# Sparse masked graph attention and neighbour aggregation, with a dense path

A Trainium2 kernel in Tile, and a series of changes to it. Each change is traced through the code, then its result is given.

`sparse_part` cuts the rows into 22 blocks and gathers each row's listed neighbours, up to the counts in `SLOTS` and `HUB_SLOTS`. `y_block` multiplies blocks of x on the tensor engine and stores y rows in DRAM, while `attend`, `attend_one` and `attend_shares` fetch neighbour rows by indirect DMA from the GpSimd queue, mostly into the nine `g` slots, and build softmax-weighted sums `r` piece by piece. Each sum is turned on the tensor engine through `tr` tiles in PSUM, multiplied by the value weights alone ("v") or in pairs ("p"), normalised and scattered to `x1_d`, whose rows the second layer sums again. The lists `steps` and `jobs` fix the order of the code. Tracked dependencies order the engines, and each tag hands a slot on once the last reader of its tile is done.

## The inputs

The reference program's inputs, by name, type and shape:

~~~text
x: float32 [2708, 1024]
adj: float32 [2708, 2708]
L0_gnn_W_q: float32 [1024, 1024]
L0_gnn_b_q: float32 [1024]
L0_gnn_W_k: float32 [1024, 1024]
L0_gnn_b_k: float32 [1024]
L0_gnn_W_v: float32 [1024, 1024]
L0_gnn_b_v: float32 [1024]
L1_gnn_weight: float32 [1024, 1024]
L1_gnn_bias: float32 [1024]
~~~

## The kernel

This version passes the check below. Parts that the changes do not touch are left out, as marked.

~~~python
import math
from contextlib import ExitStack
import concourse.bass as bass
import concourse.tile as tile
from concourse import mybir
from concourse._compat import with_exitstack
from concourse.masks import make_identity
F32 = mybir.dt.float32
BF16 = mybir.dt.bfloat16
I32 = mybir.dt.int32
U16 = mybir.dt.uint16
U8 = mybir.dt.uint8
AF = mybir.ActivationFunctionType
ALU = mybir.AluOpType
AX = mybir.AxisListType
PSUM = bass.MemoryType.PSUM
DRAM = bass.MemoryType.DRAM
P = 128
EPS = 1e-5
MASKED = -10000.0
FAR = 1.0e30
HALF = 512
HUB = 32
HUB_SLOTS = 11
HUB_KEYS = 80
FAMILY = 8
SLOTS = [15, 11, 8, 6, 5, 4, 3, 2] + [13, 5, 4, 4, 3, 3, 3, 2, 2, 2, 1, 1, 1, 0]
ALONE = [8]
MIXED = [7]
PIECE = 6
KEYS = 24
RANGES = 6
CLASSES = list(range(1, 14)) + [15, 17, 20, 24]
EARLY = 15
G1 = 9
RB = 3
REC = 28
ROW, DEG, OFF = 24, 25, 26
@with_exitstack
def kernel_body(
    ctx: ExitStack,
    tc: tile.TileContext,
    x: bass.AP,
    xT: bass.AP,
    adj: bass.AP,
    adjT: bass.AP,
# ... lines 47 to 59 left out
def sparse_part(ctx, tc, x, xT, adj, wqT, wkT, wvT, bq, bk, bv, w1, b1, out):
    nc = tc.nc
    N, D = x.shape
    DC = D // P
    NH = D // HALF
    scale = 1.0 / math.sqrt(D)
    NB = (N + P - 1) // P
    assert NB == len(SLOTS)
    rows = [min(P, N - b * P) for b in range(NB)]
    NBP = NB * P
    G = P // HUB
    GW = N // G
    assert GW * G == N
    KW = HUB_KEYS + HUB_SLOTS + 5
    J0 = SLOTS[0]
    YW = D + 4
    URGENT = 2000
    last = [b for b in range(NB) if SLOTS[b] == 0]
    single = [b for b in range(NB) if SLOTS[b] == 1]
    dram = ctx.enter_context(tc.tile_pool(name="scratch", bufs=1, space=DRAM))
    y_ds = [dram.tile([n, YW], F32, name=f"y{f}_d") for f, n in enumerate((FAMILY * P, N - FAMILY * P))]
    x1_d = dram.tile([N, D], F32, name="x1_d")
    tab_ds = [dram.tile([n, REC], I32, name=f"tab{f}_d") for f, n in enumerate((FAMILY * P, NBP - FAMILY * P))]
    keys_d = dram.tile([P * KW, 1], F32, name="keys_d")
    flags = ctx.enter_context(tc.tile_pool(name="flags", bufs=1))
    flag = flags.tile([1, 1], I32, name="flag")
    es = ExitStack()
    with es:
        const = es.enter_context(tc.tile_pool(name="const", bufs=1))
        stat = es.enter_context(tc.tile_pool(name="stat", bufs=4))
        wm_pool = tc.alloc_tile_pool(name="wm", bufs=1, side="right", reuse_waits="tile")
        wv_pool = tc.alloc_tile_pool(name="wv", bufs=1, side="right", reuse_waits="tile")
        wk_pool = tc.alloc_tile_pool(name="wk", bufs=1, side="right")
        p_o = es.enter_context(tc.tile_pool(name="p_o", bufs=4, space=PSUM))
        p_tr = es.enter_context(tc.tile_pool(name="p_tr", bufs=3, space=PSUM))
        p_mm = es.enter_context(tc.tile_pool(name="p_mm", bufs=1, space=PSUM))
        lists = tc.alloc_tile_pool(name="lists", bufs=1)
        la = tc.alloc_tile_pool(name="la", bufs=3)
        wb = tc.alloc_tile_pool(name="wb", bufs=1)
        def load_rows(dst, src, r0, n, queue=nc.sync):
            m = n // 16 * 16
            queue.dma_start(out=dst[:m], in_=src[r0:r0 + m])
            if m < n:
                queue.dma_start(out=dst[m:n], in_=src[r0 + m:r0 + n])
        bq_sb = const.tile([P, DC], F32, name="bq_sb")
        bk_sb = const.tile([P, DC], F32, name="bk_sb")
        nc.sync.dma_start(out=bq_sb, in_=bq)
        nc.sync.dma_start(out=bk_sb, in_=bk)
        wq_i = [wm_pool.tile([P, 2, D], F32, name=f"wq_i{q}", tag=f"m{q}") for q in range(4)]
        wk_i = wk_pool.tile([P, DC, D], F32, name="wk_i")
# ... lines 110 to 114 left out
        ident = const.tile([P, P], F32, name="ident")
        make_identity(nc, ident)
        ones = const.tile([P, P], F32, name="ones")
        nc.vector.memset(ones, 1.0)
        eps = const.tile([P, 1], F32, name="eps")
        nc.vector.memset(eps, EPS)
        xbT = const.tile([P, DC], F32, name="xbT")
        tabs = const.tile([P, NB, REC], I32, name="tabs")
        degs = const.tile([P, NB], F32, name="degs")
        valid = const.tile([P, NB, max(SLOTS[1:])], F32, name="valid")
        less = const.tile([P, NB, max(SLOTS[1:])], F32, name="less")
        tab0 = const.tile([P, REC], I32, name="tab0")
        valid0 = const.tile([P, J0], F32, name="valid0")
        less0 = const.tile([P, J0], F32, name="less0")
        slot0 = {b: sum(SLOTS[:b]) for b in range(NB)}
        slot0["hub"] = sum(SLOTS)
        scores = const.tile([P, sum(SLOTS) + HUB_SLOTS], F32, name="scores")
        nms = const.tile([P, NB], F32, name="nms")
        nc.vector.memset(nms, 0.0)
        u_col = const.tile([P, DC], F32, name="u_col")
        y_col = const.tile([P, DC], F32, name="y_col")
        bqk = const.tile([P, 1], F32, name="bqk")
        iota = lists.tile([P, N], U16, name="iota")
        nc.gpsimd.iota(iota, pattern=[[1, N]], base=1, channel_multiplier=0,
                       allow_small_or_imprecise_dtypes=True)
        own_i = lists.tile([P, NB], I32, name="own_i")
        nc.gpsimd.iota(own_i, pattern=[[P, NB]], base=0, channel_multiplier=1)
        own = lists.tile([P, NB], F32, name="own")
        places_i = lists.tile([P, max(SLOTS)], I32, name="places_i")
        nc.gpsimd.iota(places_i, pattern=[[1, max(SLOTS)]], base=0, channel_multiplier=0)
        places = const.tile([P, max(SLOTS)], F32, name="places")
        nc.vector.tensor_copy(places, places_i)
        lower = const.tile([P, P], F32, name="lower")
# ... lines 148 to 150 left out
        def bcast_rows(dst, col):
            for g in range(DC // 4):
                tr = p_tr.tile([P, 4, P], F32, name="tr")
                for k in range(4):
                    c = g * 4 + k
                    nc.tensor.transpose(tr[:, k, :], col[:, c:c + 1].to_broadcast([P, P]), ident)
                nc.scalar.copy(dst[:, g * HALF:(g + 1) * HALF], tr.rearrange("p a b -> p (a b)"))
        junk = lists.tile([P, N], U8, name="junk")
        cnt = lists.tile([P, NB], F32, name="cnt")
        neg = lists.tile([P, NB], F32, name="neg")
        keys = lists.tile([P, NB, KEYS], F32, name="keys")
# ... lines 162 to 166 left out
        def load_adj():
            b = len(loaded)
            if b < NB:
                a = la.tile([P, N], F32, name="a")
                load_rows(a, adj, b * P, rows[b])
                loaded.append(a)
        listed = [0]
        def list_columns():
# ... lines 175 to 180 left out
            few = lists.tile([P, 8 * (len(cuts) - 1)], F32, name="few", bufs=2)
# ... lines 182 to 188 left out
        b_bc = la.tile([P, N], F32, name="a")
# ... lines 190 to 192 left out
        wq_o = [wv_pool.tile([P, DC, 2 * P], F32, name=f"wq_o{q}", tag=f"v{q}") for q in range(4)]
        wk_o = wb.tile([P, DC, D], F32, name="wk_o")
        def flip_w(dst, src):
            n = 0
            for c in range(DC):
                for g in range(DC // 4):
                    tr = p_tr.tile([P, 4, P], F32, name="tr")
# ... lines 200 to 215 left out
        for c in range(DC):
            nc.vector.scalar_tensor_tensor(junk[:, D:2 * D], wk_i[:, c, :], 1.0, bq_bc, op0=ALU.mult,
                                           op1=ALU.mult, accum_out=y_col[:, c:c + 1])
        nc.vector.scalar_tensor_tensor(junk[:, :DC], bq_sb, scale, bk_sb, op0=ALU.mult,
                                       op1=ALU.mult, accum_out=bqk)
        wk_pool.release()
        xa = tc.alloc_tile_pool(name="xa", bufs=2, side="right", reuse_waits="tile")
        xs = xa.tile([P, DC, NB], F32, name="xs", bufs=1)
        junka = xa.tile([P, P], F32, name="junka", bufs=1)
        xts = []
        def load_x():
            b = len(xts)
            if b == NB:
                return
            r0, n = b * P, rows[b]
            xt = xa.tile([P, DC, P], F32, name="xt", bufs=3)
            if n < P:
                nc.gpsimd.memset(xt, 0.0)
            nc.sync.dma_start(out=xt[:, :, :n], in_=xT[:, r0:r0 + n].rearrange("(c p) n -> p c n", p=P))
            xts.append(xt)
        load_adj()
        load_x()
        load_x()
        load_x()
        yos = [xa.tile([P, YW], F32, name=f"yo{k}", bufs=1) for k in range(2)]
        def y_block(b):
            r0, n = b * P, rows[b]
            xt = xts[b]
            if b == NB - 1:
# ... lines 245 to 249 left out
            if b == NB - 1:
                assert n <= HUB
                po = p_o.tile([P, HALF], F32, name="po")
# ... lines 253 to 265 left out
            for h in range(NH):
                k0, k1 = h * HALF, (h + 1) * HALF
                po = p_o.tile([P, HALF], F32, name="po")
# ... lines 269 to 272 left out
                with tc.high_priority(URGENT):
                    nc.vector.tensor_add(yo[:n, k0:k1], po[:n], y_bc[:n, k0:k1])
            products.append(put)
            if b < NB - 1:
                column_sums(b, firsts)
            load_x()
            nc.sync.dma_start(out=y_d[o0:o0 + n, :D], in_=yo[:n, :D])
        def column_sums(b, behind=None):
            for c in range(DC):
                put = nc.scalar.activation(junka, xts[b][:, c, :], AF.Copy, accum_out=xs[:, c, b:b + 1])
                if behind is not None and c % 2 == 0:
                    follow(put, behind[c // 2])
        def follow(later, earlier, same=False):
            kind = mybir.DependencyClass.NoSync if same else mybir.DependencyClass.Sync
            tc.add_manual_dep(later.ins, earlier.ins.name, mybir.DependencyInfo(kind, mybir.DependencyReason.DATA),
                              reason="an engine's queue shall not stand still for a transfer")
        def gather_at(src, at, n, dst, op=ALU.bypass):
            nc.gpsimd.indirect_dma_start(out=dst[:n], out_offset=None, in_=src,
                                         in_offset=bass.IndirectOffsetOnAxis(ap=at, axis=0), compute_op=op)
            return dst
        def gather_slot(src, at, n, dst):
            nc.gpsimd.indirect_dma_start(out=dst[:n], out_offset=None, in_=src,
                                         in_offset=bass.IndirectOffsetOnAxis(ap=at, axis=0),
                                         bounds_check=N - 1, oob_is_err=False)
            return dst
        tab_h = const.tile([P, HUB_SLOTS], I32, name="tab_h")
        valid_h = const.tile([P, HUB_SLOTS], F32, name="valid_h")
        less_h = const.tile([P, HUB_SLOTS], F32, name="less_h")
        rec_h = const.tile([P, REC], I32, name="rec_h")
        to_h = const.tile([P, HUB], F32, name="to_h")
        to_0 = const.tile([P, P - HUB], F32, name="to_0")
        far_h = const.tile([P, P], F32, name="far_h")
        far_0 = const.tile([P, P], F32, name="far_0")
        top2 = const.tile([P, 2], F32, name="top2")
        bad = const.tile([P, 1], F32, name="bad")
        def far_from(alike, far):
            nc.vector.tensor_scalar(far, alike, -FAR, FAR, op0=ALU.mult, op1=ALU.add)
        def deal_hub():
            tmp = lists
            a0 = tmp.tile([P, GW], F32, name="a0")
            def small(name, n=1, dt=F32):
                return tmp.tile([P, n], dt, name=name)
# ... lines 315 to 337 left out
            num_k = tmp.tile([P, GW], U16, name="num_k")
# ... lines 339 to 357 left out
            mm = p_mm.tile([P, HALF], F32, name="mm")
# ... lines 359 to 369 left out
            mm = p_mm.tile([P, HALF], F32, name="mm")
# ... lines 371 to 405 left out
            tr = p_tr.tile([P, 4, P], F32, name="tr")
# ... lines 407 to 425 left out
        NK = len(CLASSES) + 2
        families = [(0, FAMILY), (FAMILY, NB - FAMILY)]
        deg = lists.tile([P, NB], F32, name="deg")
        hot_f = [lists.tile([P, NK * nb], F32, name=f"hot{f}") for f, (b0, nb) in enumerate(families)]
        def by_class(t, nb):
            return t.rearrange("p (k b) -> p k b", b=nb)
        def quarters_of(name):
            return [[wv_pool.tile([P, DC // 2, HALF], F32, name=f"{name}{i}{j}", tag=f"v{2 * i + j}") for j in range(2)]
                    for i in range(2)]
        def sort_begin(f):
            b0, nb = families[f]
            bs = slice(b0, b0 + nb)
            got = lists.tile([P, nb, KEYS], F32, name=f"got{f}")
            nc.vector.tensor_scalar(got, keys[:, bs, :], 0.0, None, op0=ALU.is_gt)
            capn = lists.tile([P, nb], F32, name=f"capn{f}")
# ... lines 441 to 445 left out
            past = lists.tile([P, nb], F32, name=f"past{f}")
            nc.vector.tensor_scalar(past, own[:, bs], float(N), float(NK - 2), op0=ALU.is_ge, op1=ALU.add)
            kk = lists.tile([P, nb], F32, name=f"kk{f}")
# ... lines 449 to 454 left out
        def sort_end(f):
            b0, nb = families[f]
            bs, NKB = slice(b0, b0 + nb), NK * nb
            before = p_mm.tile([P, HALF], F32, name="mm")
            nc.tensor.matmul(before[:, :NKB], lower, hot_f[f], start=True, stop=True)
            total = p_tr.tile([P, 4, P], F32, name="tr").rearrange("p a b -> p (a b)")
            nc.tensor.matmul(total[:, :NKB], ones, hot_f[f], start=True, stop=True)
            one_row = lists.tile([P, NKB], F32, name=f"one_row{f}")
            nc.vector.memset(one_row, 1.0)
            upto = lists.tile([P, NKB], F32, name=f"upto{f}")
# ... lines 465 to 468 left out
            pos = lists.tile([P, nb], F32, name=f"pos{f}")
            nc.vector.tensor_reduce(pos, by_class(upto, nb).rearrange("p k b -> p b k"), AX.X, ALU.add)
            pos_i = lists.tile([P, nb], I32, name=f"pos_i{f}")
            nc.vector.tensor_copy(pos_i, pos)
            rec = lists.tile([P, nb, REC], I32, name=f"rec{f}")
            nc.vector.memset(rec[:, :, ROW:], 0)
            fill = lists.tile([P, nb, ROW], F32, name=f"fill{f}")
# ... lines 476 to 492 left out
        def masks(ok, less_, d):
            shape = list(ok.shape)
            of = [places[:, :shape[-1]], d.to_broadcast(shape)] if len(shape) == 2 else \
                [places[:, :shape[2]].unsqueeze(1).to_broadcast(shape), d.unsqueeze(2).to_broadcast(shape)]
            put = nc.vector.tensor_tensor(ok, *of, op=ALU.is_lt)
            nc.vector.tensor_scalar(less_, ok, FAR, -FAR, op0=ALU.mult, op1=ALU.add)
            return put
        def records_back(f, behind=None):
            b0, nb = families[f]
            bs, js = slice(b0, b0 + nb), slice(0, max(SLOTS[max(b0, 1):b0 + nb]))
            if f == 0:
                deg0 = lists.tile([P, 1], F32, name="deg0")
# ... lines 505 to 510 left out
        m_sb = [wm_pool.tile([P, 2, YW], F32, name=f"m_sb{q}", tag=f"m{q}") for q in range(4)]
# ... lines 512 to 515 left out
        for i in range(DC):
            for h in range(NH):
                hs = slice(h * HALF, (h + 1) * HALF)
                po = p_o.tile([P, HALF], F32, name="po")
# ... lines 520 to 531 left out
        y_bc = xa.tile([P, YW], F32, name="y_bc", bufs=1)
        bcast_rows(y_bc, y_col)
        u_bc = xa.tile([P, D], F32, name="u_bc", bufs=1)
        bcast_rows(u_bc, u_col)
        mm = p_mm.tile([P, HALF], F32, name="mm")
# ... lines 537 to 564 left out
        hp = es.enter_context(tc.tile_pool(name="hub", bufs=1, reuse_waits="tile"))
        wp = es.enter_context(tc.tile_pool(name="work", bufs=2, reuse_waits="tile"))
        gp = es.enter_context(tc.tile_pool(name="g0", bufs=G1, reuse_waits="tile"))
        bias_bc = hp.tile([P, D], F32, name="bias_bc", tag="bias")
        part = hp.tile([P, D], F32, name="part")
        junkv = hp.tile([P, D], U8, name="junkv")
        junks = hp.tile([P, D], U8, name="junks")
        def g_tile():
            return gp.tile([P, D], F32, name="g", tag="g")
# ... lines 574 to 576 left out
        c_all = stat.tile([P, NB - 1, YW - D], F32, name="c_all", bufs=1)
        nc.vector.memset(c_all, 0.0)
        def row_constants(f):
            b0, end = families[f][0], min(sum(families[f]), NB - 1)
            for b in range(b0, end):
                xg = g_tile()
                nc.sync.dma_start(out=xg, in_=x[b * P:(b + 1) * P])
                nc.vector.scalar_tensor_tensor(junkv, xg, 1.0, u_bc, op0=ALU.mult, op1=ALU.mult, accum_out=c_all[:, b, 0:1])
            put = nc.vector.tensor_scalar(c_all[:, b0:end, 0], c_all[:, b0:end, 0], y_bc[:, D:D + 1], None, op0=ALU.add)
            nc.sync.dma_start(out=y_ds[f][:(end - b0) * P, D:].rearrange("(b p) e -> p b e", p=P), in_=c_all[:, b0:end])
            return put
        put = row_constants(0)
        records_back(1, put)
        def gather(src, b, word, n):
            return gather_slot(src, tabs[:n, b, word:word + 1], n, g_tile())
        def gather_x(src, b):
            xr = wp.tile([P, D], F32, name="xr", bufs=3)
            return gather_at(src, tabs[:rows[b], b, ROW:ROW + 1], rows[b], xr)
        def gather_y(b):
            yg = wp.tile([P, YW], F32, name="yg")
            return gather_at(y_ds[b >= FAMILY][:, :], tabs[:rows[b], b, OFF:OFF + 1], rows[b], yg)
        def scatter(dst, b, n, src, group):
            put = nc.gpsimd.indirect_dma_start(
                out=dst, out_offset=bass.IndirectOffsetOnAxis(ap=tabs[:n, b, ROW:ROW + 1], axis=0),
                in_=src[:n], in_offset=None)
            tc.declare_no_dep(put.ins, group=group, reason="disjoint rows: a row's number is in one record")
            tc.add_to_no_dep_group(group, put.ins)
        def flip(r, rT=None):
            rT = wp.tile([P, DC, P], F32, name="rT") if rT is None else rT
            for g in range(DC // 4):
                tr = p_tr.tile([P, 4, P], F32, name="tr")
                for k in range(4):
                    c = g * 4 + k
                    nc.tensor.transpose(tr[:, k, :], r[:, c * P:(c + 1) * P], ident)
                nc.scalar.copy(rT[:, g * 4:g * 4 + 4, :], tr)
            return rT
        def flip_shares(shares, rT=None):
            rT = wp.tile([P, DC, P], F32, name="rT") if rT is None else rT
            for g in range(DC // 4):
                tr = p_tr.tile([P, 4, P], F32, name="tr")
                for k in range(4):
                    c, at = g * 4 + k, 0
                    for r, to in shares:
                        n = to.shape[1]
                        nc.tensor.matmul(tr[:, k, at:at + n], r[:, c * P:(c + 1) * P], to, start=True, stop=True)
                        at += n
                nc.scalar.copy(rT[:, g * 4:g * 4 + 4, :], tr)
            return rT
        def project(rT, w):
            po = []
            for h in range(NH):
                acc = p_o.tile([P, HALF], F32, name="po")
                for c in range(DC):
                    put = nc.tensor.matmul(acc, rT[:, c, :], w[c // 4][h][:, c % 4, :],
                                           start=(c == 0), stop=(c == DC - 1))
                po.append(acc)
            products.append(put)
            return po
        def project_mean(rT, w):
            acc = p_o.tile([P, HALF], F32, name="po")
# ... lines 637 to 642 left out
            quarters = hp.tile([P, D // G], F32, name="quarters")
            nc.scalar.copy(quarters, acc[:, :D // G])
            po = []
            for h in range(NH):
                acc = p_o.tile([P, HALF], F32, name="po")
# ... lines 648 to 654 left out
        def norm(t, sm, n, sm2=None):
            nm = stat.tile([P, 1], F32, name="lnm")
# ... lines 657 to 660 left out
            vs = stat.tile([P, 1], F32, name="vs")
            nc.scalar.activation(junks[:n], t[:n], AF.Square, bias=nm[:n], accum_out=vs[:n])
            lv = stat.tile([P, 1], F32, name="lv")
            nc.scalar.activation(lv[:n], vs[:n], AF.Ln, bias=eps[:n], scale=1.0 / D)
            near = stat.tile([P, 1], F32, name="near")
            nc.scalar.activation(near[:n], lv[:n], AF.Exp, scale=-0.5)
            ve = stat.tile([P, 1], F32, name="ve")
            nc.vector.scalar_tensor_tensor(ve[:n], vs[:n], D * EPS, near[:n], op0=ALU.add, op1=ALU.mult)
            nc.vector.tensor_scalar(ve[:n], ve[:n], near[:n], -0.5 / D, op0=ALU.mult, op1=ALU.mult)
            rstd = stat.tile([P, 1], F32, name="rstd")
            nc.vector.scalar_tensor_tensor(rstd[:n], ve[:n], 1.5, near[:n], op0=ALU.add, op1=ALU.mult)
            nmr = stat.tile([P, 1], F32, name="nmr")
# ... lines 673 to 675 left out
        def norm_halves(t, stats):
            mv = stat.tile([P, 2], F32, name="mv")
            nc.vector.bn_aggr(out=mv, in_=stats.rearrange("p h e -> p (h e)"))
            lv = stat.tile([P, 1], F32, name="lv")
            nc.scalar.activation(lv, mv[:, 1:2], AF.Ln, bias=eps)
            near = stat.tile([P, 1], F32, name="near")
            nc.scalar.activation(near, lv, AF.Exp, scale=-0.5)
            ve = stat.tile([P, 1], F32, name="ve")
            nc.vector.scalar_tensor_tensor(ve, mv[:, 1:2], EPS, near, op0=ALU.add, op1=ALU.mult)
            nc.vector.tensor_scalar(ve, ve, near, -0.5, op0=ALU.mult, op1=ALU.mult)
            rstd = stat.tile([P, 1], F32, name="rstd")
            nc.vector.scalar_tensor_tensor(rstd, ve, 1.5, near, op0=ALU.add, op1=ALU.mult)
            nmr = stat.tile([P, 1], F32, name="nmr")
# ... lines 689 to 691 left out
        def half_stats():
            return stat.tile([P, NH, nc.vector.BN_STATS_DIM], F32, name="halves", bufs=2)
        def score(yg, xg, s, n):
            nc.vector.scalar_tensor_tensor(junkv[:n], yg[:n, :D], scale, xg[:n], op0=ALU.mult, op1=ALU.mult,
                                           accum_out=s)
        def masked_scores(b, j0, s, yg, less):
            n, m = s.shape
            z = scores[:n, slot0[b] + j0:slot0[b] + j0 + m]
            nc.vector.scalar_tensor_tensor(z, s, yg[:n, D:D + 1], less, op0=ALU.add, op1=ALU.add)
            return z
        def pieces(J):
            parts = -(-J // PIECE)
            return [(J * i // parts, J * (i + 1) // parts) for i in range(parts)]
        def attend(b, got):
# ... lines 706 to 708 left out
            for i, (j0, j1) in enumerate(cut):
                m = j1 - j0
                xg = [gather(x, b, j, n) for j in range(j0, j1)]
                s = stat.tile([P, PIECE], F32, name="s")
# ... lines 713 to 715 left out
                nm = nms[:n, b:b + 1] if len(cut) == 1 else stat.tile([P, 1], F32, name="nm", bufs=6)[:n]
                nc.vector.tensor_reduce(nm, z, AX.X, ALU.max, negate=True)
                if i:
                    both = nms[:n, b:b + 1] if i == len(cut) - 1 else stat.tile([P, 1], F32, name="nm", bufs=6)[:n]
                    nc.vector.tensor_tensor(both, nm, nm_past, op=ALU.min)
                    nm = both
                    turn = stat.tile([P, 1], F32, name="turn")
                    nc.scalar.activation(turn[:n], nm_past, AF.Exp, bias=nm, scale=-1.0)
                den = stat.tile([P, 1], F32, name="den")
                pr = stat.tile([P, PIECE], F32, name="pr")
# ... lines 726 to 728 left out
                if i == len(cut) - 1:
                    rden = stat.tile([P, 1], F32, name="rden")
# ... lines 731 to 734 left out
                if b in MIXED:
# ... lines 736 to 738 left out
                    r = mean_rows(b)
                elif i:
                    nc.vector.tensor_scalar(r[:n], r[:n], turn[:n], None, op0=ALU.mult)
                else:
                    r = xb_pools[0].tile([P, D], F32, name="r") if b in ALONE else wp.tile([P, D], F32, name="r", bufs=RB)
                    nc.scalar.activation(r[:n], xg[0][:n], AF.Copy, scale=pr[:n, 0:1])
                for j in range(0 if i or b in MIXED else 1, m):
                    nc.vector.scalar_tensor_tensor(r[:n], xg[j][:n], pr[:n, j:j + 1], r[:n], op0=ALU.mult, op1=ALU.add)
                nm_past, den_past = nm, den
                if i == len(cut) - 1:
                    got[b] = r
                yield
        def mean_rows(b):
            n = rows[b]
            rest = stat.tile([P, 1], F32, name="rest")
            nc.vector.tensor_scalar(rest[:n], valid[:n, b, 0:1], -1.0, 1.0, op0=ALU.mult, op1=ALU.add)
            r = wp.tile([P, D], F32, name="r", bufs=RB)
            nc.scalar.activation(r[:n], xb_bc[0][:n], AF.Copy, scale=rest[:n])
            return r
        def attend_one(b, got):
# ... lines 759 to 766 left out
            s = stat.tile([P, 1], F32, name="s1")
# ... lines 768 to 770 left out
        def finish0(b, po, xr):
            n = rows[b]
            t = xb_pools[0].tile([P, D], F32, name="t", bufs=3) if b in [0] + last else wp.tile([P, D], F32, name="t")
# ... lines 774 to 777 left out
            sm = stat.tile([P, 1], F32, name="sm")
# ... lines 779 to 782 left out
        def attend_shares(b, got):
            if b == "hub":
                J, tab, far_less, rec, to, far, top, r = HUB_SLOTS, tab_h, less_h, rec_h, to_h, far_h, top2[:, 0:1], part
            else:
                J, tab, far_less, rec, to, far, top = J0, tab0, less0, tab0, to_0, far_0, top2[:, 1:2]
                r = wp.tile([P, D], F32, name="r", bufs=RB)
            yg = wp.tile([P, YW], F32, name="yg")
            gather_at(y_ds[0][:, :], rec[:, OFF:OFF + 1], P, yg)
            for i, (j0, j1) in enumerate(pieces(J)):
                m = j1 - j0
                xg = [gather_slot(x, tab[:, j:j + 1], P, g_tile()) for j in range(j0, j1)]
                s = stat.tile([P, PIECE], F32, name="s")
# ... lines 795 to 797 left out
                nm = stat.tile([P, 1], F32, name="nm", bufs=6)
                nc.vector.tensor_reduce(nm, z, AX.X, ALU.max, negate=True)
                if i:
                    both = stat.tile([P, 1], F32, name="nm", bufs=6)
                    nc.vector.tensor_tensor(both, nm, nm_past, op=ALU.min)
                    nm = both
                    turn = stat.tile([P, 1], F32, name="turn")
                    nc.scalar.activation(turn, nm_past, AF.Exp, bias=nm, scale=-1.0)
                den = stat.tile([P, 1], F32, name="den")
                pr = stat.tile([P, PIECE], F32, name="pr")
# ... lines 808 to 820 left out
            tr = p_tr.tile([P, 4, P], F32, name="tr")
            nc.tensor.transpose(tr[:, 0, :], nm.to_broadcast([P, P]), ident)
            tops = stat.tile([P, P], F32, name="tops", bufs=1)
            nc.vector.tensor_add(tops, tr[:, 0, :], far)
            nc.vector.tensor_reduce(top, tops, AX.X, ALU.min)
            turn = stat.tile([P, 1], F32, name="turn")
# ... lines 827 to 830 left out
            mm = p_mm.tile([P, HALF], F32, name="mm")
            nc.tensor.matmul(mm[:, :1], tops, den, start=True, stop=True)
            rden = stat.tile([P, 1], F32, name="rden")
            nc.vector.reciprocal(rden, mm[:, :1])
            nc.vector.tensor_tensor(turn, turn, rden, op=ALU.mult)
            take = stat.tile([P, to.shape[1]], F32, name=f"take{b}", bufs=1)
# ... lines 837 to 840 left out
        def turn_pair(flips, pool):
            A = []
            for k, flip_to in enumerate(flips):
                rT = (pool if k else wp).tile([P, DC, P], F32, name="rT", bufs=2)
                A.append(flip_to(rT))
            if len(flips) == 1:
                return A, None
            (a11, a12), (a21, a22) = [(a[:, :DC // 2], a[:, DC // 2:]) for a in A]
            s_all = wm_pool.tile([P, 4, DC // 2, P], F32, name="s_all", tag="m3")
            S = [s_all[:, i] for i in range(4)]
            nc.vector.tensor_add(S[0], a21, a22)
            nc.vector.tensor_sub(S[1], S[0], a11)
            nc.vector.tensor_sub(S[2], a11, a21)
            halves_turned.append(nc.vector.tensor_sub(S[3], a12, S[1]))
            return A, S
        def differences():
            return [wm_pool.tile([P, DC // 2, HALF], F32, name=f"t{k}", tag=f"m{k - 2}") for k in (2, 3, 4)]
        def half_products(acc, a, w, start=True, stop=True):
            for k in range(DC // 2):
                put = nc.tensor.matmul(acc, a[:, k], w[:, k], start=start and k == 0, stop=stop and k == DC // 2 - 1,
                                       skip_group_check=True)
            return put
        def halves_of(t):
            return t[:, :HALF], t[:, HALF:]
        def bank():
            return p_o.tile([P, HALF], F32, name="po")
        def add(to, acc, what):
            with tc.high_priority(URGENT):
                nc.vector.tensor_add(to, acc, what)
# ... lines 870 to 902 left out
        def halves_of_turned(a):
            return a[:, :DC // 2], a[:, DC // 2:]
        def project_pair(pair, A, S):
            ts = [(xb_pools[0] if k else wp).tile([P, D], F32, name="t", bufs=2 + k) for k in range(2)]
            bias = halves_of(bias_bc)
            def whole(k, h, acc, what):
                add(halves_of(ts[k])[h], acc, what)
            pair_products(A, S, wv_q, wv_t, [bias, bias], [halves_of(t) for t in ts], whole, pair == pairs[-1])
            return ts
        def finish_pair(pair, ts):
            for k, (b, t) in enumerate(zip(pair, ts)):
                ends = half_stats() if k and pair == pairs[-1] else None
                xr, sums = pair_x[b], [stat.tile([P, 1], F32, name=f"sm{h}", bufs=6) for h in range(NH)]
# ... lines 916 to 924 left out
                scatter(x1_d[:, :], b, P, t, "x1")
        nc.sync.dma_start(out=bias_bc, in_=bv.to_broadcast([P, D]))
        STEP, Y_END, P_END, END, SLOT, SMALL = 14.7, 2.8, 5.0, 3.3, 2.6, 1.5
        got, xb_bc, xb_pools, pair_x = {}, [], [], {}
        running = {}
        joining, step = [], [0]
        jobs = [6, 5, 4, 3, 2, 2, 1, 1, "hub", "hub", 0, 0, 0]
        pairs = [(7, 20), (19, 18), (17, 8), (16, 11), (15, 10), (9, 14), (13, 12)]
        late_jobs = [7, 20, 8, 19, 18, 8, 17, 8, 16, 11, 15, 10, 20, 9, 14, 19, 13, 12, 18]
        late = set(late_jobs)
        jobs, late_jobs = jobs + late_jobs, len(late_jobs)
        steps = [("y", 8), ("y", 9), ("y", 10), ("y", 11), ("y", 12), ("v", 6), ("y", 13), ("v", 5), ("y", 14), ("v", 4), ("y", 15), ("v", 3),
                 ("y", 16), ("v", 2), ("y", 17), ("y", 18), ("y", 19), ("y", 20), ("y", 21)]
        steps += [("v", b) for b in [1, 0] + last] + [("p", pair) for pair in pairs]
        def blocks_of(step):
            return [] if step[0] == "y" else [step[1]] if step[0] == "v" else list(step[1])
        assert sorted(b for step_ in steps for b in blocks_of(step_)) == list(range(NB))
        for b in last:
            got[b] = None
        def run_job():
            b = jobs.pop(0)
            if b not in running:
                running[b] = (attend_one if b in single else attend_shares if b in (0, "hub") else attend)(b, got)
            next(running[b])
            J = HUB_SLOTS if b == "hub" else SLOTS[b]
            return 1.6 if b in single else SMALL + SLOT * J / len(pieces(J))
        def turn0(b):
            if b in last:
                rT = hp.tile([P, DC, HUB], F32, name="mean", tag="y0T")
                nc.scalar.copy(rT, xbT.unsqueeze(2).to_broadcast([P, DC, HUB]))
                return rT
            return flip_shares([got["hub"], got[0]]) if b == 0 else flip(got[b])
# ... lines 957 to 960 left out
        for i, (kind, b) in enumerate(steps):
# ... lines 962 to 973 left out
            if kind == "p" and b == pairs[0]:
# ... lines 975 to 979 left out
                nc.vector.tensor_sub(wv_t[2], q21, wv_t[0])
            for c in [c for st in steps[i:i + 3] for c in blocks_of(st) if not (left_y and c in late)]:
                while c not in done0 and c not in got and c != 0:
                    credit -= run_job()
            while 0 in jobs and i >= 15:
                credit -= run_job()
            while jobs and credit > 0 and len([c for c in got if c not in done0 and c not in ALONE and c != "hub"]) < (RB - 1 if left_y else RB):
                if left_y and len(jobs) <= late_jobs:
                    break
                credit -= run_job()
            for k, c in steps[i:i + 2]:
                if k != "y" and c not in turned and not (left_y and k == "p"):
                    turned[c] = turn0(c) if k == "v" else turn_pair([lambda rT, r=got[b_]: flip(r, rT) for b_ in c], xb_pools[0])
                    done0.update(blocks_of((k, c)))
            if kind == "y":
                if b == NB - 5:
                    row_constants(1)
                y_block(b)
                credit -= Y_END
                left_y -= 1
                if left_y == 0:
                    xa.release()
                    xb_pool = tc.alloc_tile_pool(name="xb", bufs=1, side="right", reuse_waits="tile")
                    xb_pools.append(xb_pool)
                    xb_bc.append(xb_pool.tile([P, D], F32, name="xb_bc"))
# ... lines 1005 to 1019 left out
        cap = stat.tile([P, NB], F32, name="cap", bufs=1)
# ... lines 1021 to 1027 left out
        over = stat.tile([P, NB], F32, name="over", bufs=1)
# ... lines 1029 to 1033 left out
        zero = stat.tile([P, 1], F32, name="zero", bufs=1)
        nc.vector.tensor_reduce(zero, scores, AX.X, ALU.max)
        nc.vector.tensor_max(bad, bad, zero)
        low = stat.tile([P, NB], F32, name="low", bufs=1)
        nc.vector.tensor_scalar(low, nms, 9000.0, None, op0=ALU.is_gt)
        nc.vector.tensor_add(over, over, low)
        some = stat.tile([P, 1], F32, name="some", bufs=1)
# ... lines 1041 to 1045 left out
        mm = p_tr.tile([P, 4, P], F32, name="tr")
# ... lines 1047 to 1050 left out
        cp = tc.alloc_tile_pool(name="c", bufs=1, side="right", reuse_waits="tile")
        (w11, t1), (w21, w22) = w1_q
        t2, t3, t4 = w1_t = differences()
        bias1 = hp.tile([P, D], F32, name="bias1", tag="bias")
        nc.sync.dma_start(out=bias1, in_=b1.to_broadcast([P, D]))
        units = [(20,), (19, 18), (17, 16), (15, 1), (14, 2), (7, 8), (9, 3), (4, 10), (6, 0), (5, 11), (12, 13)]
        assert sorted(last + [b for unit in units for b in unit]) == list(range(NB))
        last_norm = applied[-1]
        firsts = []
        def sum_rows(b, k=0, behind=None):
            if b == "hub":
                n, tab, ok, r = P, tab_h, valid_h, part
            else:
                n, tab, ok = (P, tab0, valid0) if b == 0 else (rows[b], tabs[:, b, :SLOTS[b]], valid[:, b, :SLOTS[b]])
                r = (cp if k else wp).tile([P, D], F32, name="r", bufs=RB)
            for j in range(tab.shape[1] if b else J0):
                if j == 0 and b not in [0, "hub"] + single + MIXED:
                    gather_slot(x1_d[:, :], tab[:n, 0:1], n, r)
                    continue
                xg = gather_slot(x1_d[:, :], tab[:n, j:j + 1], n, g_tile())
                if j == 0:
                    put = nc.vector.tensor_scalar(r[:n], xg[:n], ok[:n, 0:1], None, op0=ALU.mult)
                    firsts.append(put)
                else:
                    put = nc.vector.scalar_tensor_tensor(r[:n], xg[:n], ok[:n, j:j + 1], r[:n], op0=ALU.mult, op1=ALU.add)
# ... lines 1076 to 1079 left out
        def gather_x1(b, k=0):
            n = rows[b]
            xr = (cp if k else wp).tile([P, D], F32, name="xr", bufs=2 if k else 3)
            follow(nc.scalar.copy(xr[:n], bias1[:n]), last_norm, same=True)
            return gather_at(x1_d[:, :], tabs[:n, b, ROW:ROW + 1], n, xr, ALU.add)
        def finish1(b, t, sums):
            n = rows[b]
            if sums is None:
                sums = [stat.tile([P, 1], F32, name=f"sm{h}", bufs=6) for h in range(NH)]
# ... lines 1089 to 1095 left out
        def turn1(unit, rs):
            return turn_pair([lambda rT, b=b, r=r: flip_shares([(part, to_h), (r, to_0)], rT) if b == 0 else flip(r, rT)
                              for b, r in zip(unit, rs)], cp)
        def work1(unit, A, S, xrs):
            ts = [wp.tile([P, D], F32, name="t", tag="t" if k % 2 == 0 else "yg") for k, _ in enumerate(unit)]
            sums = [[stat.tile([P, 1], F32, name=f"sm{h}", bufs=6) for h in range(NH)] for _ in unit]
            def whole(k, h, acc, what):
                with tc.high_priority(URGENT):
                    nc.vector.scalar_tensor_tensor(halves_of(ts[k])[h], acc, 1.0, what, op0=ALU.mult, op1=ALU.add,
                                                   accum_out=sums[k][h])
                    if k and unit == units[-1]:
                        if len(sums[k]) == NH:
                            sums[k].append(half_stats())
                        nc.vector.bn_stats(out=sums[k][-1][:, h, :], in_=halves_of(ts[k])[h])
# ... lines 1110 to 1152 left out
    return raised
def dense_part(tc, x, xT, adj, adjT, wqT, wkT, wvT, bq, bk, bv, w1, b1, out):
    with ExitStack() as ctx:
        dense_body(ctx, tc, x, xT, adj, adjT, wqT, wkT, wvT, bq, bk, bv, w1, b1, out)
def dense_body(ctx, tc, x, xT, adj, adjT, wqT, wkT, wvT, bq, bk, bv, w1, b1, out):
    nc = tc.nc
    N, D = x.shape
    DC = D // P
    HALF = 512
    NH = D // HALF
# ... lines 1163 to 1173 left out
    NC = len(sizes)
    FULL = sizes.count(P)
    chunks = list(zip(starts, sizes))
    blocks = [list(range(c, min(c + 2, NC))) for c in range(0, NC, 2)]
    QB = 2 * P
    keys = [(k, min(HALF, N - k)) for k in range(0, N, HALF)]
    def span(t):
        q0 = starts[blocks[t][0]]
        return q0, sum(sizes[c] for c in blocks[t])
    dram = ctx.enter_context(tc.tile_pool(name="scratch", bufs=1, space=DRAM))
    v_d = dram.tile([N, D], F32, name="v_d")
    x1_d = dram.tile([N, D], F32, name="x1_d")
    const = ctx.enter_context(tc.tile_pool(name="const", bufs=1))
    stat = ctx.enter_context(tc.tile_pool(name="stat", bufs=4))
    negh = const.tile([P, 1], F32, name="negh")
    nc.vector.memset(negh, -0.5)
    def load_rows(dst, src, r0, n):
        m = n // 16 * 16
        nc.sync.dma_start(out=dst[:m], in_=src[r0:r0 + m])
        if m < n:
            nc.sync.dma_start(out=dst[m:n], in_=src[r0 + m:r0 + n])
    def layernorm(y, n):
        st = stat.tile([P, NH, nc.vector.BN_STATS_DIM], F32, name="st")
        for h in range(NH):
            nc.vector.bn_stats(st[:n, h, :], y[:n, h * HALF:(h + 1) * HALF])
        mv = stat.tile([P, nc.vector.BN_AGGR_DIM], F32, name="mv")
        nc.vector.bn_aggr(mv[:n], st[:n].rearrange("p h s -> p (h s)"))
        ve = stat.tile([P, 1], F32, name="ve")
        nc.vector.tensor_scalar_add(ve[:n], mv[:n, 1:2], EPS)
        rstd = stat.tile([P, 1], F32, name="rstd")
        nc.gpsimd.tensor_tensor(rstd[:n], ve[:n], negh[:n], ALU.pow)
        nc.vector.tensor_scalar(y[:n], y[:n], mv[:n, 0:1], rstd[:n], op0=ALU.subtract, op1=ALU.mult)
    with ExitStack() as layer0:
        keep = layer0.enter_context(tc.tile_pool(name="keep", bufs=1))
        kT = keep.tile([P, DC, N], F32, name="kT")
        wq_sb = keep.tile([P, DC, D], F32, name="wq_sb")
        bq_sb = keep.tile([P, DC], F32, name="bq_sb")
        bk_sb = keep.tile([P, DC], F32, name="bk_sb")
        with tc.tile_pool(name="projw", bufs=1) as wp, tc.tile_pool(name="projx", bufs=2) as xp, \
                tc.tile_pool(name="projp", bufs=4, space=PSUM) as pp:
            wk_sb = wp.tile([P, DC, D], F32, name="wk_sb")
            wv_sb = wp.tile([P, DC, D], F32, name="wv_sb")
            bv_sb = wp.tile([P, D], F32, name="bv_sb")
            def load_w(dst, src, c):
                nc.sync.dma_start(out=dst[:, c, :], in_=src[c * P:(c + 1) * P, :])
            for t in range(len(blocks)):
                q0, nq = span(t)
                xt = xp.tile([P, DC, QB], F32, name="xt")
# ... lines 1222 to 1236 left out
                for ch in blocks[t]:
                    r0, n = chunks[ch]
                    for h in range(NH):
                        hs = slice(h * HALF, (h + 1) * HALF)
                        ps = pp.tile([P, HALF], F32, name="ps")
# ... lines 1242 to 1244 left out
                        vo = xp.tile([P, HALF], F32, name="vo")
                        nc.vector.tensor_add(vo[:n], ps[:n], bv_sb[:n, hs])
                        nc.gpsimd.dma_start(out=v_d[r0:r0 + n, hs], in_=vo[:n])
                for d in range(DC):
                    ps = pp.tile([P, HALF], F32, name="ps")
# ... lines 1250 to 1254 left out
        qp = layer0.enter_context(tc.tile_pool(name="q", bufs=1))
        sp = layer0.enter_context(tc.tile_pool(name="s", bufs=4))
        wp = layer0.enter_context(tc.tile_pool(name="work", bufs=3))
        p_mm = layer0.enter_context(tc.tile_pool(name="p_mm", bufs=2, space=PSUM))
        p_tr = layer0.enter_context(tc.tile_pool(name="p_tr", bufs=2, space=PSUM))
        p_av = layer0.enter_context(tc.tile_pool(name="p_av", bufs=2 * NH, space=PSUM))
        def qproj(t):
            q0, nq = span(t)
            xq = qp.tile([P, DC, QB], F32, name="xq")
            nc.sync.dma_start(out=xq[:, :, :nq],
                              in_=xT[:, q0:q0 + nq].rearrange("(c p) n -> p c n", p=P))
            qT = qp.tile([P, DC, QB], F32, name="qT")
            for d in range(DC):
                ps = p_mm.tile([P, HALF], F32, name="mm")
# ... lines 1269 to 1273 left out
        ident = wp.tile([P, P], F32, name="ident", bufs=1)
        make_identity(nc, ident)
        def scores(t, qT):
            q0, _ = span(t)
            got = []
            for ch in blocks[t]:
                r0, n = chunks[ch]
                s = sp.tile([P, N], F32, name="s")
                load_rows(s, adj, r0, n)
                mx = stat.tile([P, len(keys)], F32, name="mx")
                for i, (k0, nk) in enumerate(keys):
                    ps = p_mm.tile([P, HALF], F32, name="mm")
# ... lines 1286 to 1290 left out
                    z = wp.tile([P, HALF], F32, name="z", bufs=1)
# ... lines 1292 to 1294 left out
                nm = stat.tile([P, 1], F32, name="nm")
                nc.vector.tensor_reduce(nm[:n], mx[:n], AX.X, ALU.max, negate=True)
                den = stat.tile([P, 1], F32, name="den")
# ... lines 1298 to 1300 left out
        def attend(t, soft):
            q0, nq = span(t)
            acc = [[p_av.tile([P, HALF], F32, name="acc") for _ in range(NH)] for _ in blocks[t]]
            def flip(c):
                k0, nk = chunks[c]
                tr = p_tr.tile([P, QB], F32, name="tr")
                for (s, _), ch in zip(soft, blocks[t]):
                    r0, n = chunks[ch]
                    nc.tensor.transpose(tr[:nk, r0 - q0:r0 - q0 + n], s[:n, k0:k0 + nk], ident[:n, :n])
                pT = wp.tile([P, QB], F32, name="pT")
                if c % 2:
                    nc.vector.tensor_copy(pT[:nk, :nq], tr[:nk, :nq])
                else:
                    nc.scalar.copy(pT[:nk, :nq], tr[:nk, :nq])
                return pT
            pT = flip(0)
            for c in range(NC):
                k0, nk = chunks[c]
                v = wp.tile([P, D], F32, name="v")
# ... lines 1320 to 1328 left out
            for j, ch in enumerate(blocks[t]):
                r0, n = chunks[ch]
                xr = wp.tile([P, D], F32, name="xr", bufs=1)
                load_rows(xr, x, r0, n)
                rden = stat.tile([P, 1], F32, name="rden")
                nc.vector.reciprocal(rden[:n], soft[j][1][:n])
                y = wp.tile([P, D], F32, name="y", bufs=2)
# ... lines 1336 to 1346 left out
    with tc.tile_pool(name="l1", bufs=1, reuse_waits="tile") as lp, \
            tc.tile_pool(name="p_h", bufs=4, space=PSUM) as p_h, \
            tc.tile_pool(name="p_o", bufs=4, space=PSUM) as p_o:
        x1 = lp.tile([P, NC, D], F32, name="x1")
        w1_sb = None
        def load_chunks(dst, src, cols):
            nc.sync.dma_start(out=dst[:, :FULL],
                              in_=src[:FULL * P, cols].rearrange("(c p) n -> p c n", p=P))
            for c in range(FULL, NC):
                r0, n = chunks[c]
                load_rows(dst[:, c, :], src[:, cols], r0, n)
        for t in range(len(blocks)):
            q0, nq = span(t)
            aT = lp.tile([P, NC, QB], F32, name="aT", bufs=2)
            load_chunks(aT[:, :, :nq], adjT, slice(q0, q0 + nq))
            if t == 0:
# ... lines 1363 to 1365 left out
                w1_sb = lp.tile([P, DC, D], F32, name="w1_sb")
                nc.sync.dma_start(out=w1_sb, in_=w1.rearrange("(c p) n -> p c n", p=P))
                b1_sb = lp.tile([P, D], F32, name="b1_sb")
                nc.sync.dma_start(out=b1_sb, in_=b1.to_broadcast([P, D]))
            hT = lp.tile([P, DC, QB], F32, name="hT", bufs=2)
            for d in range(DC):
                ph = p_h.tile([P, QB], F32, name="ph")
# ... lines 1373 to 1377 left out
            for ch in blocks[t]:
                r0, n = chunks[ch]
                y = lp.tile([P, D], F32, name="yo", bufs=2)
                for h in range(NH):
                    hs = slice(h * HALF, (h + 1) * HALF)
                    po = p_o.tile([P, HALF], F32, name="po")
# ... lines 1384 to 1390 left out
def kernel(**inputs):
# ... lines 1392 to 1396 left out
    def lay(a):
        return _np.ascontiguousarray(a)
# ... lines 1399 to 1416 left out
    for name, v in laid.items():
        arrays[f"in_{name}_dram"] = v
        args.append(nc.dram_tensor(f"in_{name}_dram", v.shape, _mybir.dt.from_np(v.dtype), kind="ExternalInput").ap())
    args.append(nc.dram_tensor("out_0_dram", x.shape, _mybir.dt.from_np(_np.dtype("float32")), kind="ExternalOutput").ap())
# ... lines 1421 to 1425 left out
~~~

## The check

Each version is built for the chip and then run in the instruction-level simulator with its race detector on. The run must end, and the outputs must be finite and agree with the reference within bounds. A version can fail by a data race (a PSUM bank conflict among them), a semaphore race, a deadlock, NaN or inf, wrong values, a read of memory that it has not written, or a refusal by the build. The simulator fills memory that was never written with NaN and refuses most reads of bytes that still belong to an earlier tile. Tile gives a tile its slot at its first write; tiles of one tag take their slots in the order in which the code first writes them, while other ready work may be reordered; a deadlock over slots is found when the kernel is built.

## Change 1, to the kernel above

~~~diff
--- before.py
+++ after.py
@@ -33,7 +33,7 @@
 CLASSES = list(range(1, 14)) + [15, 17, 20, 24]
 EARLY = 15
 G1 = 9
-RB = 3
+RB = 4
 REC = 28
 ROW, DEG, OFF = 24, 25, 26
 @with_exitstack
@@ -740,7 +740,12 @@
                 elif i:
                     nc.vector.tensor_scalar(r[:n], r[:n], turn[:n], None, op0=ALU.mult)
                 else:
-                    r = xb_pools[0].tile([P, D], F32, name="r") if b in ALONE else wp.tile([P, D], F32, name="r", bufs=RB)
+                    if b in ALONE:
+                        r = xb_pools[0].tile([P, D], F32, name="r")
+                    elif b == 1:
+                        r = wp.tile([P, D], F32, name="r1", tag="xr", bufs=3)
+                    else:
+                        r = wp.tile([P, D], F32, name="r", bufs=RB)
                     nc.scalar.activation(r[:n], xg[0][:n], AF.Copy, scale=pr[:n, 0:1])
                 for j in range(0 if i or b in MIXED else 1, m):
                     nc.vector.scalar_tensor_tensor(r[:n], xg[j][:n], pr[:n, j:j + 1], r[:n], op0=ALU.mult, op1=ALU.add)
@@ -785,7 +790,7 @@
                 J, tab, far_less, rec, to, far, top, r = HUB_SLOTS, tab_h, less_h, rec_h, to_h, far_h, top2[:, 0:1], part
             else:
                 J, tab, far_less, rec, to, far, top = J0, tab0, less0, tab0, to_0, far_0, top2[:, 1:2]
-                r = wp.tile([P, D], F32, name="r", bufs=RB)
+                r = wp.tile([P, D], F32, name="t")
             yg = wp.tile([P, YW], F32, name="yg")
             gather_at(y_ds[0][:, :], rec[:, OFF:OFF + 1], P, yg)
             for i, (j0, j1) in enumerate(pieces(J)):
@@ -929,13 +934,13 @@
         running = {}
         joining, step = [], [0]
         jobs = [6, 5, 4, 3, 2, 2, 1, 1, "hub", "hub", 0, 0, 0]
-        pairs = [(7, 20), (19, 18), (17, 8), (16, 11), (15, 10), (9, 14), (13, 12)]
+        pairs = [(5, 4), (3, 2), (1, 0), (7, 20), (19, 18), (17, 8), (16, 11), (15, 10), (9, 14), (13, 12)]
         late_jobs = [7, 20, 8, 19, 18, 8, 17, 8, 16, 11, 15, 10, 20, 9, 14, 19, 13, 12, 18]
         late = set(late_jobs)
         jobs, late_jobs = jobs + late_jobs, len(late_jobs)
-        steps = [("y", 8), ("y", 9), ("y", 10), ("y", 11), ("y", 12), ("v", 6), ("y", 13), ("v", 5), ("y", 14), ("v", 4), ("y", 15), ("v", 3),
-                 ("y", 16), ("v", 2), ("y", 17), ("y", 18), ("y", 19), ("y", 20), ("y", 21)]
-        steps += [("v", b) for b in [1, 0] + last] + [("p", pair) for pair in pairs]
+        steps = [("y", b) for b in range(FAMILY, NB)]
+        steps.insert(6, ("v", 6))
+        steps += [("v", b) for b in last] + [("p", pair) for pair in pairs]
         def blocks_of(step):
             return [] if step[0] == "y" else [step[1]] if step[0] == "v" else list(step[1])
         assert sorted(b for step_ in steps for b in blocks_of(step_)) == list(range(NB))
@@ -981,15 +986,15 @@
             for c in [c for st in steps[i:i + 3] for c in blocks_of(st) if not (left_y and c in late)]:
                 while c not in done0 and c not in got and c != 0:
                     credit -= run_job()
-            while 0 in jobs and i >= 15:
+            while 0 in jobs and i >= 12:
                 credit -= run_job()
-            while jobs and credit > 0 and len([c for c in got if c not in done0 and c not in ALONE and c != "hub"]) < (RB - 1 if left_y else RB):
+            while jobs and credit > 0 and len([c for c in got if c not in done0 and c not in ALONE and c != "hub"]) < (NB if left_y else RB):
                 if left_y and len(jobs) <= late_jobs:
                     break
                 credit -= run_job()
             for k, c in steps[i:i + 2]:
                 if k != "y" and c not in turned and not (left_y and k == "p"):
-                    turned[c] = turn0(c) if k == "v" else turn_pair([lambda rT, r=got[b_]: flip(r, rT) for b_ in c], xb_pools[0])
+                    turned[c] = turn0(c) if k == "v" else turn_pair([lambda rT, b_=b_, r=got[b_]: flip(r, rT) if b_ else flip_shares([got["hub"], r], rT) for b_ in c], xb_pools[0])
                     done0.update(blocks_of((k, c)))
             if kind == "y":
                 if b == NB - 5:
@@ -1062,7 +1067,7 @@
                 n, tab, ok, r = P, tab_h, valid_h, part
             else:
                 n, tab, ok = (P, tab0, valid0) if b == 0 else (rows[b], tabs[:, b, :SLOTS[b]], valid[:, b, :SLOTS[b]])
-                r = (cp if k else wp).tile([P, D], F32, name="r", bufs=RB)
+                r = (cp if k else wp).tile([P, D], F32, name="r", bufs=3 if k else RB)
             for j in range(tab.shape[1] if b else J0):
                 if j == 0 and b not in [0, "hub"] + single + MIXED:
                     gather_slot(x1_d[:, :], tab[:n, 0:1], n, r)
~~~

The change pairs blocks 5 to 0, raises `RB` to 4, places block 1's sum under tag `xr` and block 0's under `t`, and reorders `steps`. Two things are to be checked: whether tags `r`, `xr` and `t` have slots for every sum held until its pair is turned, and whether `turn0` for the block in `last` reads `xbT` only after it is complete.

In the new `steps`, `("y", 21)` has index 14, `("v", 21)` index 15, and the pairs (5, 4), (3, 2), (1, 0) indices 16 to 18. Block 6 is turned at `i = 5`, so blocks 5, 4, 3 and 2 hold the four slots of tag `r`. Block 1 holds one of three `xr` slots, which leaves two for a pair. Block 0 holds one of two `t` slots, and `project_pair` takes only one from `wp`. The held sums have their slots.

`xs` keeps one column of sums per block, filled by `column_sums` inside `y_block`. The line `if b < NB - 1:` leaves block 21 to the last call's own branch, so `xbT`, which has the shape of `xs` reduced over the blocks and is formed in lines left out, is complete only behind `y_block(21)`.

At `i = 14` the loop over `steps[i:i + 2]` already reaches `("v", 21)`. The guard `not (left_y and k == "p")` lets a "v" step through, so `nc.scalar.copy(rT, xbT.unsqueeze(2).to_broadcast([P, DC, HUB]))` stands in the code before `y_block(21)`. No dependency makes a read wait for a later write. The copy reads `xbT` unwritten.

Verdict: it reads memory that it has not written, or goes out of bounds.

Result: the version read memory that it had not written, or went out of bounds.

~~~text
RuntimeError: Attempt to read data for sbuf tensor xbT_135 (id: 17) accessed memory that's uninitialized
~~~

## Change 2, to the kernel above

~~~diff
--- before.py
+++ after.py
@@ -33,7 +33,7 @@
 CLASSES = list(range(1, 14)) + [15, 17, 20, 24]
 EARLY = 15
 G1 = 9
-RB = 3
+RB = 4
 REC = 28
 ROW, DEG, OFF = 24, 25, 26
 @with_exitstack
@@ -740,7 +740,12 @@
                 elif i:
                     nc.vector.tensor_scalar(r[:n], r[:n], turn[:n], None, op0=ALU.mult)
                 else:
-                    r = xb_pools[0].tile([P, D], F32, name="r") if b in ALONE else wp.tile([P, D], F32, name="r", bufs=RB)
+                    if b in ALONE:
+                        r = xb_pools[0].tile([P, D], F32, name="r")
+                    elif b == 1:
+                        r = wp.tile([P, D], F32, name="r1", tag="xr", bufs=3)
+                    else:
+                        r = wp.tile([P, D], F32, name="r", bufs=RB)
                     nc.scalar.activation(r[:n], xg[0][:n], AF.Copy, scale=pr[:n, 0:1])
                 for j in range(0 if i or b in MIXED else 1, m):
                     nc.vector.scalar_tensor_tensor(r[:n], xg[j][:n], pr[:n, j:j + 1], r[:n], op0=ALU.mult, op1=ALU.add)
@@ -785,7 +790,7 @@
                 J, tab, far_less, rec, to, far, top, r = HUB_SLOTS, tab_h, less_h, rec_h, to_h, far_h, top2[:, 0:1], part
             else:
                 J, tab, far_less, rec, to, far, top = J0, tab0, less0, tab0, to_0, far_0, top2[:, 1:2]
-                r = wp.tile([P, D], F32, name="r", bufs=RB)
+                r = wp.tile([P, D], F32, name="t")
             yg = wp.tile([P, YW], F32, name="yg")
             gather_at(y_ds[0][:, :], rec[:, OFF:OFF + 1], P, yg)
             for i, (j0, j1) in enumerate(pieces(J)):
@@ -929,13 +934,13 @@
         running = {}
         joining, step = [], [0]
         jobs = [6, 5, 4, 3, 2, 2, 1, 1, "hub", "hub", 0, 0, 0]
-        pairs = [(7, 20), (19, 18), (17, 8), (16, 11), (15, 10), (9, 14), (13, 12)]
+        pairs = [(5, 4), (3, 2), (1, 0), (7, 20), (19, 18), (17, 8), (16, 11), (15, 10), (9, 14), (13, 12)]
         late_jobs = [7, 20, 8, 19, 18, 8, 17, 8, 16, 11, 15, 10, 20, 9, 14, 19, 13, 12, 18]
         late = set(late_jobs)
         jobs, late_jobs = jobs + late_jobs, len(late_jobs)
-        steps = [("y", 8), ("y", 9), ("y", 10), ("y", 11), ("y", 12), ("v", 6), ("y", 13), ("v", 5), ("y", 14), ("v", 4), ("y", 15), ("v", 3),
-                 ("y", 16), ("v", 2), ("y", 17), ("y", 18), ("y", 19), ("y", 20), ("y", 21)]
-        steps += [("v", b) for b in [1, 0] + last] + [("p", pair) for pair in pairs]
+        steps = [("y", b) for b in range(FAMILY, NB)]
+        steps.insert(6, ("v", 6))
+        steps += [("v", b) for b in last] + [("p", pair) for pair in pairs]
         def blocks_of(step):
             return [] if step[0] == "y" else [step[1]] if step[0] == "v" else list(step[1])
         assert sorted(b for step_ in steps for b in blocks_of(step_)) == list(range(NB))
@@ -981,15 +986,15 @@
             for c in [c for st in steps[i:i + 3] for c in blocks_of(st) if not (left_y and c in late)]:
                 while c not in done0 and c not in got and c != 0:
                     credit -= run_job()
-            while 0 in jobs and i >= 15:
+            while 0 in jobs and i >= 12:
                 credit -= run_job()
-            while jobs and credit > 0 and len([c for c in got if c not in done0 and c not in ALONE and c != "hub"]) < (RB - 1 if left_y else RB):
+            while jobs and credit > 0 and len([c for c in got if c not in done0 and c not in ALONE and c != "hub"]) < (NB if left_y else RB):
                 if left_y and len(jobs) <= late_jobs:
                     break
                 credit -= run_job()
             for k, c in steps[i:i + 2]:
-                if k != "y" and c not in turned and not (left_y and k == "p"):
-                    turned[c] = turn0(c) if k == "v" else turn_pair([lambda rT, r=got[b_]: flip(r, rT) for b_ in c], xb_pools[0])
+                if k != "y" and c not in turned and not (left_y and (k == "p" or c in last)):
+                    turned[c] = turn0(c) if k == "v" else turn_pair([lambda rT, b_=b_, r=got[b_]: flip(r, rT) if b_ else flip_shares([got["hub"], r], rT) for b_ in c], xb_pools[0])
                     done0.update(blocks_of((k, c)))
             if kind == "y":
                 if b == NB - 5:
@@ -1062,7 +1067,7 @@
                 n, tab, ok, r = P, tab_h, valid_h, part
             else:
                 n, tab, ok = (P, tab0, valid0) if b == 0 else (rows[b], tabs[:, b, :SLOTS[b]], valid[:, b, :SLOTS[b]])
-                r = (cp if k else wp).tile([P, D], F32, name="r", bufs=RB)
+                r = (cp if k else wp).tile([P, D], F32, name="r", bufs=3 if k else RB)
             for j in range(tab.shape[1] if b else J0):
                 if j == 0 and b not in [0, "hub"] + single + MIXED:
                     gather_slot(x1_d[:, :], tab[:n, 0:1], n, r)
~~~

The change pairs blocks 5 to 0 with `RB` at 4, moves two sums to tags `xr` and `t`, and holds back the turn of `last` while `left_y` is nonzero. Two things are to be checked: whether `turn0` reads `xbT` only after the last `y_block` completes it, and whether `gather_x` and `project_pair` still get slots of `xr` and `t`.

In the new `steps`, `("y", 21)` has index 14 and `("v", 21)` index 15. At `i = 14` the loop over `steps[i:i + 2]` reaches block 21, but `left_y` falls only after `y_block(b)` and becomes zero where `xa.release()` gives up the tiles `y_block(21)` reads. The guard `left_y and (k == "p" or c in last)` therefore holds this turn back. `turn0(21)` is emitted at `i = 15`, behind `y_block(21)`, so its copy of `xbT` is a tracked read after the write.

Block 6 is turned at `i = 5`, and 5, 4, 3 and 2 fill the four slots of `r`. Block 1 holds one of three `xr` slots; the other two fit a pair's two `gather_x` tiles. Block 0 holds one of two `t` slots; `project_pair` takes the other, its second tile coming from `xb_pools[0]`.

The flips of (1, 0) ask for `tr` and `rT`, never for `xr` or `t`. With two `rT` slots per pool they wait for their `rT` slots no longer than until the products of (5, 4), which have their `t`. Blocks 1 and 0 thus return their slots, and no wait closes on itself.

Verdict: it passes the check.

Result: the version passed the check.

## Change 3, on top of change 2

~~~diff
--- before.py
+++ after.py
@@ -790,7 +790,7 @@
                 J, tab, far_less, rec, to, far, top, r = HUB_SLOTS, tab_h, less_h, rec_h, to_h, far_h, top2[:, 0:1], part
             else:
                 J, tab, far_less, rec, to, far, top = J0, tab0, less0, tab0, to_0, far_0, top2[:, 1:2]
-                r = wp.tile([P, D], F32, name="t")
+                r = wp.tile([P, D], F32, name="r", bufs=RB)
             yg = wp.tile([P, YW], F32, name="yg")
             gather_at(y_ds[0][:, :], rec[:, OFF:OFF + 1], P, yg)
             for i, (j0, j1) in enumerate(pieces(J)):
~~~

The change takes block 0's accumulator `r` in `attend_shares` from tag `r` with `RB` slots instead of tag `t`. Two things are to be checked: whether tag `r` can give block 0 a slot while earlier sums await `turn_pair`, and whether block 0's `g` tiles and `tr` write never wait on a `flip` that comes later in the code.

Tag `r` has four slots. Block 6 returns its slot after its own "v" turn, block 1 lies in `xr`, and blocks 5, 4, 3 and 2 hold all four. The first flips to free one belong to pair (5, 4), which has index 16 in `steps` and is turned at `i = 15`. `while 0 in jobs and i >= 12` emits all three pieces of block 0 before that, and its `tr` transpose follows at `i = 14`. The first write of block 0's `r` therefore waits for a flip that stands later in the code.

`pieces(15)` gives three pieces of five gathers, and `G1` is 9. Five tiles of the first piece and four of the second fill tag `g`. The first five stay held until they enter the accumulator, so the tenth gather and the whole third piece have no slot. `nc.tensor.transpose(tr[:, 0, :], nm.to_broadcast([P, P]), ident)` needs the `nm` of that third piece.

Tiles of tag `tr` are first written in code order, so the flips of 5 and 4 queue behind this transpose. Block 0's `r` waits for a flip, the flip for block 0's `tr`, that for `g` slots, and those for `r`. The circle is closed.

Verdict: it deadlocks.

Result: the version deadlocked.

~~~text
DeadlockException: Deadlock detected!
Tile w100_4681 (needed by I-4685, InstDMACopy from kernel.py::1021) is waiting for a slot of tag 'v0' of pool 'wv' (bufs=1); all of that tag's slots are held by wv00_1199.
Tile w101_4682 (needed by I-4686, InstDMACopy from kernel.py::1021) is waiting for a slot of tag 'v1' of pool 'wv' (bufs=1); all of that tag's slots are held by wv01_1200.
Tile w110_4683 (needed by I-4687, InstDMACopy from kernel.py::1021) is waiting for a slot of tag 'v2' of pool 'wv' (bufs=1); all of that tag's slots are held by wv10_1201.
Tile w111_4684 (needed by I-4688, InstDMACopy from kernel.py::1021) is waiting for a slot of tag 'v3' of pool 'wv' (bufs=1); all of that tag's slots are held by wv11_1202.
[cut]
~~~
